# A change to a kernel

A Trainium2 kernel in raw Bass. Each change is traced through the code before it is run; then its result is given, and at the end why.

## The inputs

From the reference program:

~~~python
kernel_name = 'mk_seq_postln_d2_jaxref_r8_93d863'
~~~

The reference program's inputs, by name, type and shape:

~~~text
L0_attn_x: float32 [16, 512, 128]
L0_attn_Wq: float32 [128, 128]
L0_attn_Wk: float32 [128, 128]
L0_attn_Wv: float32 [256, 128]
L0_attn_Wg: float32 [256, 128]
L0_attn_Wo: float32 [128, 256]
L0_attn_g_norm_w: float32 [64]
L0_ffn_router_kernel_DE: float32 [128, 8]
L0_ffn_kernel_gating_EDF: float32 [8, 128, 256]
L0_ffn_kernel_up_EDF: float32 [8, 128, 256]
L0_ffn_kernel_down_EFD: float32 [8, 256, 128]
L1_attn_Wq: float32 [8, 16, 16]
L1_attn_Wk: float32 [8, 16, 16]
L1_attn_Wv: float32 [8, 16, 16]
L1_attn_W1: float32 [128, 128]
L1_attn_W2: float32 [128, 128]
L1_attn_gn_w: float32 [128]
L1_attn_gn_b: float32 [128]
L1_ffn_Wg: float32 [128, 8]
L1_ffn_W1: float32 [8, 128, 512]
L1_ffn_W3: float32 [8, 128, 512]
L1_ffn_W2: float32 [8, 512, 128]
~~~

## The kernel

This version passes the check below. Parts that the changes do not touch are left out, as marked.

~~~python
import concourse.bass as bass
from concourse import mybir
from contextlib import ExitStack
P = 128
SEQS, T, D = 16, 512, 128
CH = T // P
TILES = SEQS * CH
TOKENS = SEQS * T
E, TOPK = 8, 2
ROWS = 256
STEPS = TOKENS * TOPK // ROWS + E - 1
REGION = TOKENS + ROWS
# ... lines 13 to 28 left out
    def __init__(self, n, half, odd, quarter=None, slot=None):
        self.n, self.half, self.odd, self.quarter, self.slot = n, half, odd, quarter, slot
# ... lines 31 to 38 left out
def wait_count(eng, sem, n):
    if isinstance(n, int) and n <= 0:
        return
    eng.wait_ge(sem, n)
# ... lines 43 to 54 left out
def run_steps(eng, first, last, count, lags, body, between=(), unroll=2):
    total = count + max(lags)
    for s in range(unroll * first):
        body([turn(s // unroll, s % unroll, lag, count, unroll) for lag in lags])
        if s < len(between):
            between[s]()
    with eng.Fori(first, last) as i:
        for sub in range(unroll):
            body([turn(i, sub, lag, count, unroll) for lag in lags])
    for s in range(unroll * last, total):
        body([turn(s // unroll, s % unroll, lag, count, unroll) for lag in lags])
def build(nc, x, w_proj, wo, gnorm, rope, router0, gate0, up0, down0,
# ... lines 67 to 74 left out
    with whole:
# ... lines 76 to 94 left out
        psum = [whole.enter_context(nc.psum_tensor(f"bank{i}", [P, 512], F32)) for i in range(8)]
# ... lines 96 to 112 left out
        def clear_semaphores():
            with nc.Block() as between:
                @between.gpsimd
                def _(pool):
# ... lines 117 to 130 left out
        class InverseRoot:
# ... lines 132 to 139 left out
            def compute(self, dve, v, t):
# ... lines 141 to 146 left out
                for _ in range(self.ROUNDS):
# ... lines 148 to 221 left out
        class Router:
            def __init__(self, name, sb, sem, w_router, keep_logits):
# ... lines 224 to 229 left out
                self.xT = sb(name + "_xT", [P, T])
# ... lines 231 to 256 left out
            def logits_mm(self, pe, bank, t):
                pe.wait_ge(self.xT_there, t.n + 1)
                wait_count(pe, self.idx_there, t.n)
                for c in range(CH):
                    last = nc.tensor.matmul(bank[:, c * E:(c + 1) * E], self.xT[:, c * P:(c + 1) * P],
                                            self.w[:], start=True, stop=True)
                last.then_inc(self.lg_mm, 1)
            def choose(self, dve, bank, t):
                ch = self.chain
                dve.wait_ge(self.lg_mm, t.n + 1)
                ch.start(dve, t)
                lg = bank[:, 0:CH * E].rearrange("p (c e) -> p c e", c=CH)
                if self.keep_logits:
                    nc.vector.tensor_copy(logits[:, bass.ds(t.n * CH, CH), :], lg)
                ch.link(nc.vector.tensor_copy(self.lg[:], lg))
                wait_apart(dve)
                for c in range(CH):
                    last = nc.vector.max(self.mx[:, c, :], self.lg[:, c, :])
                ch.link(last)
                wait_apart(dve)
                for c in range(CH):
                    last = nc.vector.max_index(self.mi[:, c, :], self.mx[:, c, :], self.lg[:, c, :])
                ch.link(last)
                if self.keep_logits:
                    nc.vector.tensor_copy(top_l[:, bass.ds(t.n, 1), :].rearrange("p o (k c) -> p (o k) c", k=TOPK),
                                          self.mx[:, :, 0:TOPK].rearrange("p c k -> p k c"))
                if not self.keep_logits:
                    wait_count(dve, self.th_there, t.n - 1)
                    nc.vector.tensor_tensor(self.dif[t.odd][:], self.mx[:, :, 0], self.mx[:, :, 1], ALU.subtract
                                            ).then_inc(self.dif_there, 1)
                ch.link(nc.vector.tensor_copy(self.ix[:], self.mi[:, :, 0:TOPK].rearrange("p c k -> p k c")))
                ch.link(nc.vector.tensor_tensor(
                    self.pick[:], c_iota[:].unsqueeze(1).to_broadcast([P, TOPK * CH, E]),
                    self.ix[:].rearrange("p k c -> p (k c)").unsqueeze(2).to_broadcast([P, TOPK * CH, E]),
                    ALU.is_equal))
                ch.end()
                nc.vector.tensor_tensor(self.picked[:], self.pick[:, 0:CH, :], self.pick[:, CH:, :],
                                        ALU.add).then_inc(self.picks, 1)
# ... lines 295 to 308 left out
            def rows_of(self, dve, bank, t):
                ch = self.chain2
                dve.wait_ge(self.ranks_mm, t.n + 1)
                ch.start(dve, t)
                ch.link(nc.vector.tensor_tensor(
                    self.rows[:], bank[:, 0:CH * E].rearrange("p (c e) -> p c e", c=CH),
                    base[:].unsqueeze(1).to_broadcast([P, CH, E]), ALU.add))
                nc.vector.tensor_tensor(base[:], bank[:, CH * E:CH * E + E], base[:], ALU.add)
                for k in range(TOPK):
                    last = nc.vector.tensor_tensor(self.rowk[:, k * CH:(k + 1) * CH, :],
                                                   self.pick[:, k * CH:(k + 1) * CH, :], self.rows[:], ALU.mult)
                ch.link(last)
                ch.link(nc.vector.tensor_reduce(self.dst[:], self.rowk[:], AX.X, ALU.add))
                ch.end()
                nc.vector.tensor_copy(self.idx[t.odd][:], self.dst[:]).then_inc(self.idx_there, 1)
# ... lines 324 to 348 left out
            def scatter_pair(self, pool, t, q, pace=None, count=0):
                if q == 0:
                    pool.wait_ge(self.idx_there, t.n + 1)
                    pool.wait_ge(self.copied, t.n + 1)
                    pool.wait_ge(self.places, TOPK * t.n + TOPK)
                if pace:
                    pool.wait_ge(pace, count)
                if q == 0 or pace:
                    wait_apart(pool, 5 + 2 * q + t.odd)
                for j in (2 * q, 2 * q + 1):
                    nc.gpsimd.indirect_dma_start(
                        out=scattered[0:E * REGION, :],
                        out_offset=bass.IndirectOffsetOnAxis(ap=self.idx[t.odd][:, j:j + 1], axis=0),
                        in_=self.x[j // CH][t.odd][:, j % CH, :], in_offset=None).then_inc(self.sent[t.odd], 16)
# ... lines 363 to 404 left out
        def retention0():
            ph = ExitStack()
            with ph:
# ... lines 408 to 447 left out
                T0, T1, S0, S1, U, O, A0, A1 = psum
                LG, RK = U[:, 256:256 + CH * E], U[:, 384:384 + CH * E + E]
# ... lines 450 to 454 left out
                xT_mm, x_hi_there, xT_ev = sem("xT_mm"), sem("x_hi_there"), sem("xT_ev")
                q_mm, k_mm, v_mm, g_mm = sem("q_mm"), sem("k_mm"), sem("v_mm"), sem("g_mm")
# ... lines 457 to 459 left out
                sc_mm, sT_there = sem("sc_mm"), sem("sT_there")
# ... lines 461 to 464 left out
                y_mm, r_there, x1_there, x1_kept = sem("y_mm"), sem("r_there"), sem("x1_there"), sem("x1_kept")
                ch_ss = Chain(sem("ch_ss"))
                lags = [0, 1, 2, 3]
# ... lines 468 to 473 left out
                def _(sp):
# ... lines 475 to 500 left out
                def _(pool):
# ... lines 502 to 507 left out
                    def body(ts):
                        a, b, c, d, e = ts
                        if e:
                            router.scatter_pair(pool, e, 0)
                            if b:
                                router.scatter_pair(pool, e, 1, sc_mm, CH * b.n + 2)
                            else:
                                router.scatter_pair(pool, e, 1)
                            if a:
                                router.scatter_pair(pool, e, 2, q_mm, a.n + 1)
                            else:
                                router.scatter_pair(pool, e, 2)
                            if b:
                                router.scatter_pair(pool, e, 3, sc_mm, CH * b.n + CH)
                            else:
                                router.scatter_pair(pool, e, 3)
# ... lines 524 to 527 left out
                    run_steps(pool, first, last, SEQS, lags + [lags[-1] + 1], body)
# ... lines 529 to 531 left out
                def _(act):
                    def body(ts):
# ... lines 534 to 541 left out
                        if b:
                            act.wait_ge(kt_mm, b.n + 1)
                            nc.scalar.copy(kt[:], T1[:, 0:(CH - 1) * P].rearrange("p (c k) -> p c k", c=CH - 1)
                                           ).then_inc(kt_ev, 1)
                        if d:
                            act.wait_ge(router.tp, d.n + 1)
                            nc.scalar.copy(router.xT[:], T0[:, :]).then_inc(router.xT_there, 1)
                        if b:
                            wait_count(act, og_there, 2 * b.n)
                            act.wait_ge(g_mm, b.n + 1)
# ... lines 552 to 564 left out
                        if c:
                            act.wait_ge(ogT_mm, c.n + 1)
                            for j, bank in enumerate((T0, T1)):
                                nc.scalar.copy(ogT[:, j, :], bank[:, :]).then_inc(ogT_ev, 1)
                        if a:
# ... lines 570 to 572 left out
                            wait_count(act, sc_mm, CH * (a.n - 1))
# ... lines 574 to 590 left out
                    run_steps(act, first, last, SEQS, lags, body)
                @block.vector
                def _(dve):
# ... lines 594 to 603 left out
                    def masked_scores(b, c):
                        dve.wait_ge(sc_mm, CH * b.n + c + 1)
                        nc.vector.tensor_tensor(sT[c % 2][:], (S0, S1)[c % 2][:].rearrange("p (h t) -> p h t", h=H0),
                                                c_causal[:].unsqueeze(1).to_broadcast([P, H0, P]),
                                                ALU.mult).then_inc(sT_there, 1)
# ... lines 609 to 616 left out
                    def body(ts):
                        a, b, c, d = ts
                        if a:
                            dve.wait_ge(x_hi_there, a.n + 1)
                            nc.vector.tensor_tensor(x_lo[a.odd][:], T0[:], x_hi[a.odd][:].bitcast(F32), ALU.subtract
                                                    ).then_inc(xT_ev, 1)
# ... lines 623 to 658 left out
                        if d:
                            router.choose(dve, LG, d)
# ... lines 661 to 667 left out
                        if c:
                            dve.wait_ge(y_mm, c.n + 1)
# ... lines 670 to 677 left out
                        if d:
                            router.rows_of(dve, RK, d)
                        if b:
                            gated(b, 1)
                    run_steps(dve, first, last, SEQS, lags, body)
                    tiles.table(dve)
                @block.tensor
                def _(pe):
# ... lines 686 to 700 left out
                    def scores(b, c):
                        wait_count(pe, sT_there, CH * b.n + c - 1)
                        nc.tensor.matmul((S0, S1)[c % 2][:], kT[b.odd][:, c * P:(c + 1) * P],
                                         qx[b.odd][:, c].rearrange("p h t -> p (h t)"),
                                         start=True, stop=True).then_inc(sc_mm, 1)
# ... lines 706 to 709 left out
                    def outputs(b, c):
# ... lines 711 to 717 left out
                        pe.wait_ge(sT_there, CH * b.n + c + 1)
# ... lines 719 to 724 left out
                    def body(ts):
                        a, b, c, d = ts
                        if a:
                            pe.wait_ge(s_x[a.odd], a.half * 16 + 16)
                            wait_count(pe, r_there, a.n - 2)
                            wait_count(pe, xT_ev, a.n)
# ... lines 731 to 733 left out
                        if b:
# ... lines 735 to 739 left out
                            project_tokens(b, 1).then_inc(g_mm, 1)
# ... lines 741 to 745 left out
                            for j in range(CH - 1):
                                mm = nc.tensor.transpose(T1[:, j * P:(j + 1) * P], kT[b.odd][:, j * P:(j + 1) * P],
# ... lines 748 to 750 left out
                        if d:
                            pe.wait_ge(x1_there, d.n + 1)
                            if a:
                                pe.wait_ge(xT_ev, a.n + 1)
# ... lines 755 to 757 left out
                        if d:
                            router.logits_mm(pe, LG, d)
# ... lines 760 to 762 left out
                        if a:
                            pe.wait_ge(xT_ev, a.n + 1)
# ... lines 765 to 775 left out
                        if c:
# ... lines 777 to 779 left out
                            else:
                                pe.wait_ge(xT_ev, a.n + 1)
                            if b:
                                pe.wait_ge(kt_ev, b.n + 1)
                            for j in range(2):
                                for i in range(CH):
                                    mm = nc.tensor.transpose((T0, T1)[j][:, i * P:(i + 1) * P],
# ... lines 787 to 794 left out
                        if c:
# ... lines 796 to 800 left out
                            mm.then_inc(y_mm, 1)
                        if b:
                            outputs(b, 2)
                        if d:
                            router.ranks_mm_(pe, RK, d)
# ... lines 806 to 810 left out
                    run_steps(pe, first, last, SEQS, lags, body)
        def experts(layer):
# ... lines 813 to 816 left out
            with ph:
                def sb(name, shape, dt=F32):
                    return ph.enter_context(nc.sbuf_tensor(f"e{layer}_" + name, shape, dt))
                def sem(name):
                    return new_sem(ph, f"e{layer}_" + name)
# ... lines 822 to 843 left out
                g_mm, u_mm, sg_there, h_there = sem("g_mm"), sem("u_mm"), sem("sg_there"), sem("h_there")
                y_mm, y_there = sem("y_mm"), sem("y_there")
# ... lines 846 to 848 left out
                lags = [0, 2, 4, 6]
# ... lines 850 to 856 left out
                def _(sp):
# ... lines 858 to 866 left out
                def _(pool):
                    def body(ts):
                        e, d = ts
                        if d:
                            pool.wait_ge(idx_there, d.n + 1)
                            pool.wait_ge(y_there, d.n + 1)
                            if layer == 0 and not (isinstance(d.n, int) and d.n + 1 >= STEPS):
                                pool.wait_ge(y_mm, d.n + 2)
# ... lines 875 to 885 left out
                    run_steps(pool, first, last, STEPS, [lags[-1] - 1, lags[-1] + 1], body, unroll=4)
# ... lines 887 to 889 left out
                def _(act):
                    def body(ts):
                        _, b, c = ts[:3]
# ... lines 893 to 899 left out
                        if c:
                            for j in range(PAIRS):
                                act.wait_ge(g_mm, PAIRS * c.n + j + 1)
                                wait_count(act, h_there, banks_before(c, j))
                                nc.scalar.activation(sgl[bank_of(j, c)][:],
                                                     GB[bank_of(j, c)][:].rearrange("p (k n) -> p k n", k=2),
                                                     ACT.Silu).then_inc(sg_there, 1)
                        d = ts[4]
                        if d:
                            act.wait_ge(y_mm, d.n + 1)
# ... lines 910 to 932 left out
                    run_steps(act, first, last, STEPS, lags + [lags[-1] + 1], body,
                              [] if layer else [nothing] * 5 + [exp_piece, tanh_piece], unroll=4)
                @block.vector
                def _(dve):
# ... lines 937 to 960 left out
                    def body(ts):
                        _, b, c, _ = ts
# ... lines 963 to 979 left out
                        if c:
                            for j in range(PAIRS):
                                dve.wait_ge(u_mm, PAIRS * c.n + j + 1)
                                dve.wait_ge(sg_there, PAIRS * c.n + j + 1)
# ... lines 984 to 986 left out
                    run_steps(dve, first, last, STEPS, lags, body, between, unroll=4)
                @block.tensor
                def _(pe):
                    pe.wait_ge((s_wx0, s_wx1)[layer], 16 * 3 * E)
                    def body(ts):
                        _, b, c, d = ts
# ... lines 993 to 998 left out
                        if c:
                            pe.wait_ge(w_there, c.n + 1)
                            pe.wait_ge(x_ev, c.n + 1)
                            for j in range(PAIRS):
                                wait_count(pe, h_there, banks_before(c, j))
                                for g, banks, done in ((0, GB, g_mm), (1, UB, u_mm)):
# ... lines 1005 to 1011 left out
                        if d:
# ... lines 1013 to 1021 left out
                            mm.then_inc(y_mm, 1)
                    run_steps(pe, first, last, STEPS, lags, body, unroll=4)
# ... lines 1024 to 1053 left out
                self.wait_loaded(dve, t)
                y, w, r = self.y[self.slot(t)], self.wt[self.slot(t)], self.r[self.slot(t)]
                self.chain.start(dve, t)
                for c in range(CH):
                    last = nc.vector.scalar_tensor_tensor(
                        r[:, c, :], y[:, c, :], w[:, c:c + 1],
                        xres[:, bass.ds(t.n * CH + c, 1), :].rearrange("p o d -> p (o d)"), ALU.mult, ALU.add)
                self.chain.link(last)
                self.chain.end()
                self.sum_second(dve, t)
            def add_second(self, dve, t):
                self.sum_second(dve, t)
                self.norm.statistics(dve, self.r[self.slot(t)], t)
            def sum_second(self, dve, t):
                y, w, r = self.y[self.slot(t)], self.wt[self.slot(t)], self.r[self.slot(t)]
                for c in range(CH):
                    last = nc.vector.scalar_tensor_tensor(r[:, c, :], y[:, CH + c, :], w[:, CH + c:CH + c + 1],
                                                          r[:, c, :], ALU.mult, ALU.add)
                last.then_inc(self.used, 1)
                dve.wait_ge(self.used, t.n + 1)
        def retention1():
            ph = ExitStack()
            with ph:
                def sb(name, shape, dt=F32):
                    return ph.enter_context(nc.sbuf_tensor("b_" + name, shape, dt))
                def sem(name):
                    return new_sem(ph, "b_" + name)
                w_q, w_k = sb("wq", [P, P]), sb("wk", [P, P])
                w_vT, c_center = sb("wvT", [P, P]), sb("center", [P, P])
                w_v = sb("wv", [P, P])
                w_1, w_2T, c_mean = sb("w1", [P, P]), sb("w2T", [P, P]), sb("mean", [P, P])
                w_2, w_2g = sb("w2", [P, P]), sb("w2g", [P, P])
                g_w, g_b = sb("gw", [P, 1]), sb("gb", [P, 1])
                gb_hi, gb_lo = sb("gb_hi", [1, D], F32R), sb("gb_lo", [1, D], F32R)
                ones_r = sb("ones_r", [1, P], F32R)
                t_q, t_k = sb("tq", [P, T]), sb("tk", [P, T])
                m_head = sb("m_head", [P, H1])
                m_par = sb("m_par", [P, 2])
                m_blk = sb("m_blk", [P, P])
                w_r = sb("wr", [P, E])
                xb = [sb(f"xb{i}", [P, CH, D]) for i in range(2)]
                xT = [sb(f"xT{i}", [P, T]) for i in range(2)]
                qr = [sb(f"qr{i}", [P, T]) for i in range(2)]
                kT = [sb(f"kT{i}", [P, T]) for i in range(2)]
                qx = [sb(f"qx{i}", [P, CH, 2, P]) for i in range(2)]
                kt = sb("kt", [P, CH - 1, P])
                vz = [sb(f"vz{i}", [P, CH, 4, 3, DH1]) for i in range(2)]
                sT = [sb(f"sT{i}", [P, 4, 4, P]) for i in range(2)]
                S = sb("S", [P, CH - 1, P])
                oc = sb("oc", [P, T])
                osq = sb("osq", [P, T])
                var = sb("var", [P, CH * H1])
                root = InverseRoot("gn", sb, sem, CH * H1)
                yb = sb("yb", [P, T])
                sgT = [sb(f"sgT{i}", [P, T]) for i in range(2)]
                oT = sb("oT", [P, T])
                r = sb("r", [P, CH, D])
                comb = Combine(sb, sem, 2)
                norm = CenteredNorm("n", sb, sem)
                router = Router("r", sb, sem, w_r, False)
                x3 = router.x[0]
                tiles = Tiles(sb, sem)
                T0, T1, U, O = psum[0:4]
                B = psum[4:8]
                LG, RK = U[:, 384:384 + CH * E], U[:, 416:416 + CH * E + E]
                VB = O[:, 0:CH * H1]
                s_w = sem("w")
                wv_mm, wv_there = sem("wv_mm"), sem("wv_there")
                w2_mm, w2_there = sem("w2_mm"), sem("w2_there")
                gb_mm, gb_hi_there, set_there = sem("gb_mm"), sem("gb_hi_there"), sem("set_there")
                zero_there = sem("zero_there")
                x2_there, x2_kept = sem("x2_there"), sem("x2_kept")
                xT_mm, xT_ev = sem("xT_mm"), sem("xT_ev")
                qk_mm, qr_there, kT_there = sem("qk_mm"), sem("qr_there"), sem("kT_there")
                v_mm, v_ev, kt_mm, kt_ev = sem("v_mm"), sem("v_ev"), sem("kt_mm"), sem("kt_ev")
                qx_there = sem("qx_there")
                sc_mm, sT_there = sem("sc_mm"), sem("sT_there")
                U_mm, S_there = sem("U_mm"), sem("S_there")
                g_mm, sg_there = sem("g_mm"), sem("sg_there")
                o_mm, sq_there, oc_there = sem("o_mm"), sem("sq_there"), sem("oc_there")
# ... lines 1134 to 1140 stand in the diff
                         (c_mean, mean), (g_w, gn_w), (g_b, gn_b), (t_q, dec_q), (t_k, dec_k), (m_head, head1),
                         (m_par, par1), (m_blk, blk1), (w_r, router1)]
                n_w = 16 * len(small)
                @block.sync
                def _(sp):
                    def body(ts):
                        z = ts[0]
                        if z:
                            comb.load(sp, z)
                            if isinstance(z.n, int) and 2 <= z.n < 2 + E:
                                load_expert(sp, 1, z.n - 2, s_wx1)
                    run_steps(sp, (2 + E) // 2, last, SEQS, [0], body)
                    tiles.fill(sp)
                @block.gpsimd
                def _(pool):
                    for i in range(2):
# ... lines 1157 to 1175 stand in the diff
                            norm.power(pool, c2)
                        if y:
                            comb.norm.power(pool, y)
                        if d:
                            router.put_places(pool, d)
                    run_steps(pool, first, last, SEQS, lags + [lags[-1] + 1], body)
                    for i in range(2):
                        pool.wait_ge(router.sent[i], SCATTERS * SEQS // 2)
                @block.scalar
                def _(act):
                    for to, src in small:
                        act.dma_start(to[:], src).then_inc(s_w, 16)
                    act.wait_ge(wv_mm, 1)
                    nc.scalar.copy(w_v[:], B[0][:, 0:P]).then_inc(wv_there, 1)
                    act.wait_ge(w2_mm, 1)
                    nc.scalar.copy(w_2[:], B[1][:, 0:P]).then_inc(w2_there, 1)
                    nc.scalar.activation(w_2g[:], B[1][:, 0:P], ACT.Copy, scale=g_w[:, 0:1]).then_inc(w2_there, 1)
                    act.wait_ge(gb_mm, 1)
                    nc.scalar.copy(gb_hi[:], B[2][0:1, 0:D]).then_inc(gb_hi_there, 1)
                    act.wait_ge(zero_there, 2)
                    def body(ts):
                        _, y, a, b, c1, c2, d = ts
                        if d:
                            act.wait_ge(router.tp, d.n + 1)
                            nc.scalar.copy(router.xT[:], T0[:, :]).then_inc(router.xT_there, 1)
                        if a:
                            act.wait_ge(xT_mm, a.n + 1)
                            nc.scalar.copy(xT[a.odd][:], T0[:, :]).then_inc(xT_ev, 1)
                            nc.scalar.copy(xres[:, bass.ds(a.n * CH, CH), :], xb[a.odd][:]).then_inc(x2_kept, 1)
                        if d:
                            act.wait_ge(x3_there, d.n + 1)
                            nc.scalar.copy(xres[:, bass.ds(d.n * CH, CH), :], x3[d.odd][:, :, 0:D]).then_inc(x3_kept, 1)
                            router.copy_rows(act, d, x3_there)
                        if b:
                            act.wait_ge(g_mm, b.n + 1)
                            wait_count(act, y_mm, b.n - 1)
                            nc.scalar.activation(sgT[b.odd][:], T1[:, :], ACT.Silu).then_inc(sg_there, 1)
                        if c1:
                            act.wait_ge(root.chain.sem, InverseRoot.LINKS * c1.n + InverseRoot.LINKS)
                            wait_count(act, ex_mm, c1.n)
                            nc.scalar.copy(yb[:].rearrange("p (n d) -> p n d", d=DH1),
                                           root.y[:].unsqueeze(2).to_broadcast([P, CH * H1, DH1])).then_inc(yb_there, 1)
                        if c2:
                            norm.squares(act, r, c2, r_there)
                        if a:
                            act.wait_ge(qr_there, a.n + 1)
                            for k in range(2):
                                li = nc.scalar.activation(qx[a.odd][:, :, k, :],
                                                          qr[a.odd][:].rearrange("p (c t) -> p c t", c=CH),
                                                          ACT.Copy, scale=m_par[:, k:k + 1])
                            li.then_inc(qx_there, 1)
                            act.wait_ge(v_mm, a.n + 1)
                            nc.scalar.copy(vz[a.odd][:].rearrange("p c g k d -> p (c g) k d")[:, :, 0:3:2, :],
                                           B[2][:].rearrange("p (n k d) -> p n k d", k=2, d=DH1)).then_inc(v_ev, 1)
                            act.wait_ge(kt_mm, a.n + 1)
                            nc.scalar.copy(kt[:], B[3][:, 0:(CH - 1) * P].rearrange("p (c k) -> p c k", c=CH - 1)
                                           ).then_inc(kt_ev, 1)
                        if b:
                            act.wait_ge(o_mm, b.n + 1)
                            wait_count(act, var_mm, b.n)
                            nc.scalar.activation(osq[:], O[:, :], ACT.Square).then_inc(sq_there, 1)
                            wait_count(act, oT_there, b.n)
                            nc.scalar.copy(oc[:], O[:, :]).then_inc(oc_there, 1)
                        if c2:
                            wait_count(act, router.sent[c2.odd], SCATTERS * c2.half)
                            wait_count(act, x3_kept, c2.n - 1)
                            norm.apply(act, r, x3[c2.odd][:, :, 0:D], c2, x3_there)
                        if y:
                            wait_count(act, xT_mm, y.n - 1)
                            wait_count(act, x2_kept, y.n - 1)
                            comb.norm.apply(act, comb.r[y.odd], xb[y.odd], y, x2_there)
                        if d:
                            router.tanh_of(act, d)
                    act.wait_ge(s_w, n_w)
                    nc.scalar.preload_act_table_set("silu_and_others")
                    run_steps(act, first, last, SEQS, lags, body)
                @block.vector
                def _(dve):
                    def masked_scores(b, h):
                        dve.wait_ge(sc_mm, 2 * b.n + h + 1)
                        for g in range(4):
                            nc.vector.tensor_tensor(sT[h][:, g, :, :], B[g][:].rearrange("p (n t) -> p n t", n=4),
                                                    c_causal[:].unsqueeze(1).to_broadcast([P, 4, P]),
                                                    ALU.mult).then_inc(sT_there, 1)
                    def body(ts):
                        z, y, a, b, c1, c2, d = ts
                        if z:
                            comb.weights(dve, z)
                        if b:
                            masked_scores(b, 0)
                            dve.wait_ge(U_mm, b.n + 1)
                            nc.vector.tensor_tensor(S[:], U[:, 0:(CH - 1) * P].rearrange("p (c n) -> p c n", n=P),
                                                    m_blk[:].unsqueeze(1).to_broadcast([P, CH - 1, P]),
                                                    ALU.mult).then_inc(S_there, 1)
                        if c1:
                            dve.wait_ge(var_mm, c1.n + 1)
                            nc.vector.tensor_scalar(var[:], VB, 1.0 / DH1, LN_EPS, ALU.mult, ALU.add).then_inc(var_there, 1)
                            dve.wait_ge(var_there, c1.n + 1)
                            root.compute(dve, var, c1)
                        if b:
                            masked_scores(b, 1)
                        if c2:
                            dve.wait_ge(y_mm, c2.n + 1)
                            dve.wait_ge(x2_kept, c2.n + 1)
# ... lines 1280 to 1291 stand in the diff
                            dve.wait_ge(ex_mm, c1.n + 1)
# ... lines 1293 to 1303 stand in the diff
                    dve.wait_ge(gb_hi_there, 1)
                    nc.vector.tensor_tensor(gb_lo[:], B[2][0:1, 0:D], gb_hi[:].bitcast(F32), ALU.subtract
                                            ).then_inc(set_there, 1)
                    run_steps(dve, first, last, SEQS, lags, body)
                    tiles.table(dve)
                @block.tensor
                def _(pe):
                    pe.wait_ge(s_w, n_w)
                    nc.tensor.matmul(B[0][:, 0:P], w_vT[:], c_center[:], start=True, stop=True).then_inc(wv_mm, 1)
                    nc.tensor.matmul(B[1][:, 0:P], w_2T[:], c_mean[:], start=True, stop=True).then_inc(w2_mm, 1)
                    pe.wait_ge(wv_there, 1)
                    pe.wait_ge(w2_there, 2)
                    nc.tensor.matmul(B[2][0:1, 0:D], g_b[:], w_2[:], start=True, stop=True).then_inc(gb_mm, 1)
                    pe.wait_ge(set_there, 2)
                    def scores(b, h):
                        for cc in range(2):
                            c = 2 * h + cc
                            for g in range(4):
                                rows = slice(32 * g, 32 * g + 32)
                                mm = nc.tensor.matmul(B[g][:, cc * 2 * P:(cc + 1) * 2 * P],
                                                      kT[b.odd][rows, c * P:(c + 1) * P],
                                                      qx[b.odd][rows, c, :, :].rearrange("p k t -> p (k t)"),
                                                      start=True, stop=True)
                        mm.then_inc(sc_mm, 1)
                    def states(b):
                        for i in range(CH - 1):
                            for j in range(i, CH - 1):
                                mm = nc.tensor.matmul(U[:, j * P:(j + 1) * P].rearrange("p (g k d) -> p g k d", k=2, d=DH1),
                                                      kt[:, i, :], vz[b.odd][:, i, :, 0:3:2, :],
                                                      start=(i == 0 and j == 0), stop=(i == j), skip_group_check=True)
                        mm.then_inc(U_mm, 1)
                    def within(b, c):
                        for k in range(2):
                            for g in range(4):
                                mm = nc.tensor.matmul(O[32 * g:32 * g + 32, c * P:(c + 1) * P],
                                                      vz[b.odd][:, c, g, k:k + 2, :].rearrange("p k d -> p (k d)"),
                                                      sT[c // 2][:, g, 2 * (c % 2) + k, :],
                                                      start=(c == 0 and k == 0), stop=(k == 1), skip_group_check=True)
                        return mm
                    def across(b):
                        for c in range(1, CH):
                            nc.tensor.matmul(O[:, c * P:(c + 1) * P], S[:, c - 1, :], qr[b.odd][:, c * P:(c + 1) * P],
                                             start=False, stop=False, skip_group_check=True)
# ... lines 1347 to 1352 stand in the diff
                            pe.wait_ge(kt_ev, b.n + 1)
                            scores(b, 0)
                            wait_count(pe, router.idx_there, b.n - 3)
                            states(b)
                        if d:
                            pe.wait_ge(x3_there, d.n + 1)
                            wait_count(pe, r_there, d.n + 1)
                            router.transposes(pe, T0, x3[d.odd][:, :, 0:D], d)
                        if c1:
                            pe.wait_ge(sq_there, c1.n + 1)
                            pe.wait_ge(oc_there, c1.n + 1)
                            for i in range(CH):
# ... lines 1365 to 1373 stand in the diff
                                pe.wait_ge(router.xT_there, d.n + 1)
                            else:
                                wait_count(pe, r_there, a.n - 3)
                                wait_count(pe, xT_ev, a.n)
                            for j in range(CH):
                                mm = nc.tensor.transpose(T0[:, j * P:(j + 1) * P], xb[a.odd][:, j, :], c_ident[:])
                            mm.then_inc(xT_mm, 1)
                        if b:
                            pe.wait_ge(sT_there, 8 * b.n + 4)
                            scores(b, 1)
                        if d:
                            pe.wait_ge(router.xT_there, d.n + 1)
                            if b:
                                pe.wait_ge(S_there, b.n + 1)
                            router.logits_mm(pe, LG, d)
                        if c2:
                            pe.wait_ge(oT_there, c2.n + 1)
                            pe.wait_ge(sg_there, c2.n + 1)
                            if a:
                                pe.wait_ge(xT_ev, a.n + 1)
                            elif d:
                                pe.wait_ge(router.xT_there, d.n + 1)
                            nc.tensor.matmul(T0[:].rearrange("p (c d) -> p c d", c=CH), ones_r[:],
                                             gb_hi[:].unsqueeze(1).to_broadcast([1, CH, D]), start=True, stop=False,
                                             skip_group_check=True)
                            nc.tensor.matmul(T0[:].rearrange("p (c d) -> p c d", c=CH), ones_r[:],
                                             gb_lo[:].unsqueeze(1).to_broadcast([1, CH, D]), start=False, stop=False,
                                             skip_group_check=True)
                            for i in range(CH):
                                nc.tensor.matmul(T0[:, i * D:(i + 1) * D], sgT[c2.odd][:, i * P:(i + 1) * P], w_2[:],
                                                 start=False, stop=False, skip_group_check=True)
                                mm = nc.tensor.matmul(T0[:, i * D:(i + 1) * D], oT[:, i * P:(i + 1) * P], w_2g[:],
                                                      start=False, stop=True, skip_group_check=True)
                            mm.then_inc(y_mm, 1)
                        if b:
# ... lines 1409 to 1414 stand in the diff
                        if c1:
                            pe.wait_ge(yb_there, c1.n + 1)
                            if b:
                                pe.wait_ge(sg_there, b.n + 1)
                            else:
                                pe.wait_ge(oT_there, c1.n)
                            for i in range(CH):
# ... lines 1422 to 1433 stand in the diff
                            mm.then_inc(v_mm, 1)
                        if b:
                            within(b, 2)
                            within(b, 3).then_inc(o_mm, 1)
                        if d:
                            router.ranks_mm_(pe, RK, d)
                        if a:
                            pe.wait_ge(kT_there, a.n + 1)
                            for j in range(CH - 1):
                                mm = nc.tensor.transpose(B[3][:, j * P:(j + 1) * P], kT[a.odd][:, j * P:(j + 1) * P],
                                                         c_ident[:])
                            mm.then_inc(kt_mm, 1)
                    run_steps(pe, first, last, SEQS, lags, body)
        def finish():
            ph = ExitStack()
            with ph:
                def sb(name, shape, dt=F32):
                    return ph.enter_context(nc.sbuf_tensor("f_" + name, shape, dt))
                def sem(name):
                    return new_sem(ph, "f_" + name)
                y = [sb(f"y{i}", [P, TOPK * CH, D]) for i in range(4)]
                r = [sb(f"r{i}", [P, CH, D]) for i in range(4)]
                x4 = [sb(f"x4{i}", [P, CH, D]) for i in range(4)]
                norm = Norm("n", sb, sem)
                got = [sem(f"got{i}") for i in range(4)]
                stored = [sem(f"stored{i}") for i in range(4)]
                summed, r_there, x4_there = sem("summed"), sem("r_there"), sem("x4_there")
                lags = [0, 1, 2, 3]
                first, last = 2, SEQS // 4
                block = ph.enter_context(nc.Block())
                @block.sync
                def _(sp):
                    def body(ts):
                        a = ts[0]
                        if a:
                            wait_count(sp, r_there, a.n - 3)
                            for k in range(TOPK):
                                sp.dma_start(y[a.slot][:, k * CH:(k + 1) * CH, :],
                                             results[:, bass.ds(a.n + k * SEQS, 1)].rearrange("p o c d -> p (o c) d")
                                             ).then_inc(got[a.slot], 16)
                    run_steps(sp, first, last, SEQS, lags, body, unroll=4)
                @block.gpsimd
                def _(pool):
                    def body(ts):
                        _, b, c, _ = ts
                        if b:
                            pool.wait_ge(got[b.slot], 16 * TOPK * b.quarter + 16 * TOPK)
                            wait_count(pool, x4_there, b.n - 3)
                            nc.gpsimd.tensor_tensor(r[b.slot][:], y[b.slot][:, 0:CH, :], xres[:, bass.ds(b.n * CH, CH), :],
                                                    ALU.add).then_inc(summed, 1)
                        if c:
                            norm.power(pool, c)
                    run_steps(pool, first, last, SEQS, lags, body, unroll=4)
                @block.vector
                def _(dve):
                    def body(ts):
                        c = ts[2]
                        if c:
                            dve.wait_ge(summed, c.n + 1)
                            wait_count(dve, x4_there, c.n - 1)
                            nc.vector.tensor_tensor(r[c.slot][:], r[c.slot][:], y[c.slot][:, CH:, :], ALU.add
                                                    ).then_inc(r_there, 1)
                            dve.wait_ge(r_there, c.n + 1)
                            norm.statistics(dve, r[c.slot], c)
                    run_steps(dve, first, last, SEQS, lags, body, unroll=4)
                @block.scalar
                def _(act):
                    def body(ts):
                        d = ts[3]
                        if d:
                            wait_count(act, stored[d.slot], 16 * d.quarter)
                            norm.apply(act, r[d.slot], x4[d.slot], d, x4_there)
                            act.wait_ge(x4_there, d.n + 1)
                            act.dma_start(out_seq[:, bass.ds(d.n, 1)].rearrange("p b c d -> p (b c) d"),
                                          x4[d.slot][:]).then_inc(stored[d.slot], 16)
                    run_steps(act, first, last, SEQS, lags, body, unroll=4)
                    for i in range(4):
                        act.wait_ge(stored[i], 16 * SEQS // 4)
        for phase in (retention0, lambda: experts(0), retention1, lambda: experts(1)):
            phase()
# ... lines 1514 to 1595 left out
~~~

## The check

Each version is built for the chip and then run in the instruction-level simulator with its race detector on. The run must end, and the outputs must be finite and agree with the reference within bounds. A version can fail by a data race, a semaphore race, a deadlock, NaN or inf, wrong values, a read of memory that it has not written, or a refusal by the build. The simulator fills memory that was never written with NaN and refuses most reads of bytes that still belong to an earlier tile. The race detector takes semaphore waits and drains, with what follows from them, as order. Queue order serves between TensorE's matmuls and transposes, except in the row-tile case below; on another engine it does not order a compute instruction's write after an earlier compute instruction's read, whatever the distance. It also counts as data races, when nothing orders them, two engines on one PSUM bank and 32-partition quadrant, reads included; two matmuls from different row tiles of one tiling mode into one bank and quadrant; and two Pool instructions in which different Q7 cores both read or both write the same 16 partitions, the cores being counted from each operand's start partition. A wait on an engine's compute instruction covers its earlier compute instructions. Most reads of SBUF or PSUM bytes last written under another tensor's name are refused, padding included.

## Change 1, to the kernel above

~~~diff
--- before.py
+++ after.py
@@ -1134,7 +1134,7 @@
                 var_mm, var_there, ex_mm, oT_there = sem("var_mm"), sem("var_there"), sem("ex_mm"), sem("oT_there")
                 yb_there = sem("yb_there")
                 y_mm, r_there, x3_there, x3_kept = sem("y_mm"), sem("r_there"), sem("x3_there"), sem("x3_kept")
-                lags = [0, 1, 2, 3, 4, 5, 6]
+                lags = [0, 1, 3, 4, 5, 6, 7]
                 first, last = 4, SEQS // 2
                 block = ph.enter_context(nc.Block())
                 small = [(w_q, bd_q), (w_k, bd_k), (w_vT, bd_vT), (c_center, center), (w_1, w1), (w_2T, w2T),
@@ -1157,19 +1157,19 @@
                         nc.gpsimd.memset(vz[i][:], 0.0).then_inc(zero_there, 1)
                     norm.set_up(pool)
                     def body(ts):
-                        _, y, a, b, _, c2, d, e = ts
+                        _, y, a, b, c1, c2, d, e = ts
                         if e:
                             router.scatter_pair(pool, e, 0)
                             if a:
                                 router.scatter_pair(pool, e, 1, xT_mm, a.n + 1)
                             else:
                                 router.scatter_pair(pool, e, 1)
-                            if b:
-                                router.scatter_pair(pool, e, 2, sc_mm, 2 * b.n + 2)
+                            if c2:
+                                router.scatter_pair(pool, e, 2, y_mm, c2.n + 1)
                             else:
                                 router.scatter_pair(pool, e, 2)
-                            if c2:
-                                router.scatter_pair(pool, e, 3, y_mm, c2.n + 1)
+                            if c1:
+                                router.scatter_pair(pool, e, 3, ex_mm, c1.n + 1)
                             else:
                                 router.scatter_pair(pool, e, 3)
                         if c2:
@@ -1280,12 +1280,12 @@
                             wait_count(dve, x3_there, c2.n)
                             nc.vector.tensor_tensor(r[:], T0[:].rearrange("p (c d) -> p c d", c=CH),
                                                     xres[:, bass.ds(c2.n * CH, CH), :], ALU.add).then_inc(r_there, 1)
-                        if d:
-                            router.choose(dve, LG, d)
                         if a:
                             dve.wait_ge(qk_mm, a.n + 1)
                             nc.vector.tensor_tensor(qr[a.odd][:], B[0][:], t_q[:], ALU.mult).then_inc(qr_there, 1)
                             nc.vector.tensor_tensor(kT[a.odd][:], B[1][:], t_k[:], ALU.mult).then_inc(kT_there, 1)
+                        if d:
+                            router.choose(dve, LG, d)
                         if c2:
                             norm.reduce(dve, c2)
                         if c1:
@@ -1293,11 +1293,12 @@
                             dve.wait_ge(oc_there, c1.n + 1)
                             wait_count(dve, y_mm, c1.n)
                             nc.vector.tensor_tensor(oT[:], T1[:, :], oc[:], ALU.mult).then_inc(oT_there, 1)
-                        if d:
-                            router.rows_of(dve, RK, d)
                         if y:
                             wait_count(dve, x2_there, y.n - 1)
                             comb.sum(dve, y)
+                        if d:
+                            router.rows_of(dve, RK, d)
+                        if y:
                             comb.norm.statistics(dve, comb.r[y.odd], y)
                     dve.wait_ge(s_w, n_w)
                     nc.vector.tensor_scalar(ones_r[:], c_ident[0:1, :], 0.0, 1.0, ALU.mult, ALU.add).then_inc(set_there, 1)
@@ -1347,6 +1348,8 @@
                     def body(ts):
                         _, _, a, b, c1, c2, d = ts
                         if b:
+                            wait_count(pe, oT_there, b.n - 1)
+                            nc.tensor.matmul(T1[:], w_1[:], xT[b.odd][:], start=True, stop=True).then_inc(g_mm, 1)
                             pe.wait_ge(qx_there, b.n + 1)
                             pe.wait_ge(kT_there, b.n + 1)
                             pe.wait_ge(v_ev, b.n + 1)
@@ -1365,9 +1368,6 @@
                                 mm = nc.tensor.matmul(VB[:, i * H1:(i + 1) * H1], osq[:, i * P:(i + 1) * P], m_head[:],
                                                       start=True, stop=True)
                             mm.then_inc(var_mm, 1)
-                        if b:
-                            wait_count(pe, oT_there, b.n - 1)
-                            nc.tensor.matmul(T1[:], w_1[:], xT[b.odd][:], start=True, stop=True).then_inc(g_mm, 1)
                         if a:
                             pe.wait_ge(x2_there, a.n + 1)
                             if d:
@@ -1409,6 +1409,12 @@
                             if c1:
                                 pe.wait_ge(var_there, c1.n + 1)
                             within(b, 0)
+                            pe.wait_ge(sT_there, 8 * b.n + 8)
+                        if a:
+                            pe.wait_ge(xT_ev, a.n + 1)
+                            nc.tensor.matmul(B[0][:], w_q[:], xT[a.odd][:], start=True, stop=True)
+                            nc.tensor.matmul(B[1][:], w_k[:], xT[a.odd][:], start=True, stop=True).then_inc(qk_mm, 1)
+                        if b:
                             pe.wait_ge(S_there, b.n + 1)
                             across(b)
                             within(b, 1)
@@ -1422,12 +1428,7 @@
                                 mm = nc.tensor.matmul(T1[:, i * P:(i + 1) * P], yb[:, i * P:(i + 1) * P], c_ident[:],
                                                       start=True, stop=True)
                             mm.then_inc(ex_mm, 1)
-                        if b:
-                            pe.wait_ge(sT_there, 8 * b.n + 8)
-                        if a:
-                            pe.wait_ge(xT_ev, a.n + 1)
-                            nc.tensor.matmul(B[0][:], w_q[:], xT[a.odd][:], start=True, stop=True)
-                            nc.tensor.matmul(B[1][:], w_k[:], xT[a.odd][:], start=True, stop=True).then_inc(qk_mm, 1)
+                        if a:
                             for j in range(CH):
                                 mm = nc.tensor.matmul(B[2][:, j * P:(j + 1) * P], xT[a.odd][:, j * P:(j + 1) * P], w_v[:],
                                                       start=True, stop=True)
~~~

### Trace

1. Hunks in order.
 - `lags` becomes `[0, 1, 3, 4, 5, 6, 7]`. Stages a to d move one step later; Pool's e gets lag 8.
 - Pool: c1 is named; scatter pair 2 now waits on `y_mm`, pair 3 on `ex_mm`.
 - DVE: qr/kT (B[0], B[1]) move before `router.choose`.
 - DVE: `rows_of` goes between `comb.sum` and `comb.norm.statistics`.
 - PE: the g matmul into T1 (`g_mm`) moves to the head of the body, leaving its place after c1's variance block.
 - PE: q/k matmuls (B[0], B[1], `qk_mm`), with the waits `sT_there` 8n+8 and `xT_ev`, move between `within(b, 0)` and `across(b)`.
 - PE: the v matmuls stay after the ex block.

2. Do the trip limits hold? `first, last = 4, 8`, unroll 2. Steps 0..7 are unrolled, 8..15 are looped, and PE's tail runs 16..22. Pool's largest lag is 8, so at step 8 e.n = 0, which is valid. Pool's total is 24, so e.n = 15 comes at step 23. Eight names unpack eight lags. At step 16 a.n = 13, also valid. Counts fit.

3. Is xb, two deep, still enough with y and a two steps apart? At step s, y.n = s-1 and a.n = s-3 share a parity. Act writes `xb[y.odd]` after `wait_count(act, xT_mm, y.n - 1)`, that is xT_mm >= s-2, which includes the transposes of a.n = s-3 in this same step. Those need `x2_there` a.n+1 = s-2, given by the apply of step s-2. Act has already waited on `xT_mm` a.n+1 at the top of its body, so there is no cycle. The other reader is Act's copy into xres, and `wait_count(act, x2_kept, y.n - 1)` covers it. The buffer is safe, first trips included: at step 3, y.n = 2 and a.n = 0, and the wait is xT_mm >= 1.

4. Does Pool's new pacing block? At step s pair 3 waits `ex_mm` c1.n+1. PE reaches ex after `yb_there`, which Act issues before its `norm.apply(c2)`, the point where Act waits on `router.sent[c2.odd]`. PE's y matmuls need `oT_there` c2.n+1 from the previous step. The DVE work before `root.compute` needs only this step's `sc_mm`, `U_mm` and `var_mm`. Nothing on that path waits on this step's scatters. No cycle is seen.

5. q/k into B[0], B[1]: score tiles of b live there until DVE's masked_scores(b, 1). PE now waits `sT_there` 8*b.n+8 just before them. DVE gives those eight after `sc_mm` 2n+2, from scores(b, 1), which PE has already issued. Next DVE takes c2 (`y_mm`, issued by PE before `within(b, 0)`), then `qk_mm`. The order agrees. kT[a.odd] and qr[a.odd] were last read by b.n-1 at the previous step; the `qk_mm` wait follows those TensorE instructions, so it covers them.

6. DVE's `choose` after qr/kT waits `lg_mm`, issued earlier on PE. `rows_of` waits `ranks_mm`, which PE issues after ex, v and `within`. DVE has issued oT and comb.sum by then, and these need `ex_mm` and loaded rows. No circular wait is visible.

7. Now the moved g matmul, steady state. T1 carries three things: g(b) written by PE, read by Act's `nc.scalar.activation(sgT[b.odd][:], T1[:, :], ACT.Silu)`; then ex(c1) written by PE, read by DVE's oT. At b.n = n the guard is `wait_count(pe, oT_there, b.n - 1)`. For n = 5, oT_there >= 4 covers oT(3), made in the previous step. In that step PE also passed `pe.wait_ge(sg_there, b.n + 1)` with b.n = 4 inside `if c1:`, so silu(4) had read T1. Middle trips are ordered.

8. First trips. b.n = 0 is step 4, where c1.n would be -1, so c1 is absent. b.n = 1 is step 5, where the guard is `wait_count(pe, oT_there, 0)`, and `wait_count` returns for n <= 0. Which wait then puts silu(0)'s read of T1 before the write of g(1)? In step 4 the `sg_there` wait is under `if c1:` and is skipped; y's `sg_there` wait is under `if c2:` and is skipped too.

9. Could another wait of PE cover silu(0)? Act's step 4 runs: the xT(1) copy (`xT_ev` 2), the x2_kept copy, then silu(0), then qx(1), v(1), kt(1), osq, oc, and `comb.norm.apply` for y. PE's step 4 waits are, beside `xT_ev` 1, made in Act's step 3:
 - `qx_there` 1, `v_ev` 1, `kt_ev` 1: made in Act's step 3, before silu(0).
 - `x2_there` 2: made in Act's step 2.
 - `xT_ev` 2: in step 4, but issued before silu(0).
 - `sT_there` 4 and 8, `S_there` 1, `kT_there` 1 and 2: made by DVE.

10. Does DVE pass on Act's progress? Before kT(1), DVE's printed waits in step 4 are `sc_mm`, `U_mm` and `qk_mm`, all PE's; c1 and c2 are absent. Its `x2_there` wait for y comes after kT(1), and asks only for 2 anyway. So `kT_there` 2, PE's last wait in step 4, says nothing of silu(0).

11. In step 5 PE's first instruction is `nc.tensor.matmul(T1[:], w_1[:], xT[b.odd][:] ...)` for b.n = 1. The next waits, `qx_there` 2 and `v_ev` 2, would cover silu(0), since Act issues them after it, but they stand behind the matmul. In the old place the matmul followed `pe.wait_ge(sq_there, c1.n + 1)` and `oc_there` with c1.n = 0, both later on Act than silu(0). The move lost exactly that cover.

12. Is it a conflict? PE writes the whole bank T1 while Act may read all of it: same bank, all quadrants. The Trainium skill's PSUM page has TensorE-write against ScalarE-read on one bank and quadrant as a collision that hardware does not arbitrate. In likely timing silu(0) ends early, as PE has scores and DVE turns to wait through, so the values would probably be right; the detector, though, goes by semaphore order, and none exists.

13. Weighing. Lag, xb, B[0]/B[1] and pacing changes hold. The single fault is the unordered pair silu(0) read / g(1) write on T1 at step 5, present on every schedule since no wait links them. The forecast is a data race reported there, ahead of any value difference.

Verdict before the run: it fails with a data race (chance of passing: 7 in 100).

### Result

The version failed with a data race.

~~~text
PsumBankConflict: PSUM bank conflict (core 0): PE WRITE(bank1) and the earlier Activation READ(bank1) both use PSUM bank 1, partitions 0-31, and nothing orders them: the earlier instruction is Activation instruction #664 and engine PE is only synchronized with Activation instructions through #662.
Prior Instruction I-6743 : ACT Activation wait:S[b_g_mm]>=1 out=[dt.float32@b_sgT0_set:[[512, 128], [1, 512]]] in=[dt.float32@bank1_set:[[512, 128], [1, 512]], 0, 1, 0] func=ActivationFunctionType.Silu  update:S[b_sg_there]++1
Current Instruction I-8726 :  PE Matmult out=[dt.float32@bank1_set:[[512, 128], [1, 512]]] in=[dt.float32@b_xT1_set:[[512, 128], [1, 512]], dt.float32@b_w1_set:[[128, 128], [1, 128]]] start_tensor_calc=True stop_tensor_calc=True tile_size=(128, 128) tile_position=(0, 0)  update:S[b_g_mm]++1
~~~

## Trying a fix

Steps 8 to 11 found this fault. ACT #664 is silu(0), waiting `b_g_mm` >= 1 and reading bank1, which is T1; I-8726 is the g(1) matmul from `b_xT1`. PE is synchronized only through Activation #662. The repair makes PE wait for `sg_there` of b.n before the moved matmul.

~~~diff
--- before.py
+++ after.py
@@ -1350,4 +1350,5 @@
                         if b:
                             wait_count(pe, oT_there, b.n - 1)
+                            wait_count(pe, sg_there, b.n)
                             nc.tensor.matmul(T1[:], w_1[:], xT[b.odd][:], start=True, stop=True).then_inc(g_mm, 1)
                             pe.wait_ge(qx_there, b.n + 1)
~~~

At b.n = 1 the new wait asks `sg_there` >= 1, which silu(0) gives after `g_mm` 1, already issued by PE, so no cycle forms. At b.n = 0 it vanishes. Later trips ask for counts that PE had already waited on under c1. Silu(n) follows the new g matmul through `g_mm`, so its increment comes after the wait. The bank users T0, U, O and B traced as ordered; left-out lines of the router and `Combine` remain the risk of a hidden second fault. Chance of passing: 87 in 100.

The patched version passed the check.

The run confirms that the added wait cures the fault and that the version passes; the patched version was not run on a chip. At b.n = 1 the wait adds the missing edge, and on later trips it repeats one that PE already has. It gives up only the freedom of g(1) to start before silu(0) ends; every line of the change stays. No other printed place needs the same repair. Beside T1, the trace above follows only B[0] and B[1] as banks; that T0, U, O, B[2] and B[3] are ordered rests on the passing run, not on a printed step.

## Why change 1 failed

The deciding rule is in the Trainium skill's PSUM page and in the check: two engines on one bank and quadrant need a semaphore between them, since hardware does not arbitrate. Before the change the matmul followed `pe.wait_ge(sq_there, c1.n + 1)` and `oc_there`, both later on Act than silu(0). It also followed the waits for b.n + 1 on `qx_there`, `v_ev` and `kt_ev`, which Act's order puts after silu(0) too, so the move lost more covers than the two that step 11 gives for the old place. On a chip an overlap would collide; whether one occurs is not run, and PE's intervening work makes it unlikely.

The trace in hindsight. The forecast was right. Step 8 decided it, by running b.n = 1 by hand and finding the zero count and both skipped `sg_there` waits. Steps 9 to 11 closed the other covers. Two details are false. Step 7 says that T1 carries three things, but the printed code puts only two results there, g and ex, as the step itself goes on to list; the ordering it draws stands. Step 5 says that DVE gives all eight `sT_there` increments after `sc_mm` 2n+2. The first four follow `sc_mm` 2n+1, from masked_scores(b, 0), and only the last four follow 2n+2; the count 8n+8 still stands after both, so the ordering holds. Step 5 also left Act's read of qr for qx unnamed; PE's `qx_there` wait, ahead of `qk_mm`, covers it. The patched version keeps the new lags, the pacing and the q/k move, so in the check the doubts of steps 3 to 6 are settled, though no run tested those hunks one by one. Steps 4, 6 and 10 lean partly on left-out lines of the scatter, `norm` and `comb` code; in steps 4 and 10 that includes `comb.weights`, which opens DVE's body.

To carry over. When a matmul that refills a PSUM bank moves ahead of other waits, list which of those waits covered the bank's last reader, and run the pipeline's first trips, where guards with count 0 and waits under an absent stage vanish.
